# A change to a kernel

A Trainium2 kernel in Tile for eight cores. Each change is traced through the code before it is run; then its result is given, and at the end why.

## The reference

~~~python
import numpy as np
import jax
import jax.numpy as jnp
def _softmax(x, axis=-1):
    return jax.nn.softmax(x, axis=axis)
def _gelu(x):
    return jax.nn.gelu(x, approximate=True)
def _silu(x):
    return jax.nn.silu(x)
def _sigmoid(x):
    return jax.nn.sigmoid(x)
def _layernorm(x, axis=-1, eps=1e-05):
    m = jnp.mean(x, axis=axis, keepdims=True)
    v = jnp.var(x, axis=axis, keepdims=True)
    return (x - m) / jnp.sqrt(v + eps)
def _scatter_add(tgt, idx, src, axis=0):
    return tgt.at[idx].add(src)
def _segment_sum(src, seg, n):
    return jax.ops.segment_sum(src, seg, n)
kernel_name = 'mk_adj_resnorm_d2_adj_r2_6a0649'
def setup_float32(seed: int=0):
    np.random.seed(seed)
    _w = jnp.asarray
    def _rec_inputs():
        import jax
        import jax.numpy as jnp
        _gk = jax.random.key(0)
        x = -0.0002928 + 1 * jax.random.normal(jax.random.fold_in(_gk, 1), (2048, 256), jnp.float32)
        _a = jax.random.bernoulli(jax.random.fold_in(_gk, 2), 0.000976562, (2048, 2048))
        _a = jnp.logical_or(_a, jnp.swapaxes(_a, -1, -2))
        _a = jnp.logical_or(_a, jnp.eye(2048, dtype=bool))
        _af = _a.astype(jnp.float32)
        _af = _af * jax.random.uniform(jax.random.fold_in(_gk, 3), (2048, 2048), jnp.float32, 0.05, 5.41998)
        adj = _af
        return (x, adj)
    x, adj = _rec_inputs()
    def _L0_gnn_setup():
        import jax, jax.numpy as jnp
        import numpy as np
        N = 4096
        D = 256
        EPS = 1e-12
        key = jax.random.key(0)
        k1, k2 = jax.random.split(key)
        cur = jax.random.normal(k1, (N, D), dtype=jnp.float32)
        incidence_m = jax.random.normal(k2, (N, N), dtype=jnp.float32)
        return {'cur': cur, 'incidence_m': incidence_m}
    _L0_gnn_all = _L0_gnn_setup()
    _L0_gnn_in = {k: v for k, v in _L0_gnn_all.items() if k in ()}
    del _L0_gnn_all
    def _L1_gnn_setup():
        import jax, jax.numpy as jnp
        import numpy as np
        N = 3072
        D_IN = 256
        D_OUT = 256
        DENSITY = 0.005
        key = jax.random.key(0)
        ks = jax.random.split(key, 12)
        x = jax.random.normal(ks[0], (N, D_IN), dtype=jnp.float32)
        adj_a = (jax.random.uniform(ks[1], (N, N)) < DENSITY).astype(jnp.float32)
        adj_b = (jax.random.uniform(ks[2], (N, N)) < DENSITY).astype(jnp.float32)
        W_sa = jax.random.normal(ks[3], (D_IN, D_OUT), dtype=jnp.float32) * (1.414 / np.sqrt(D_IN + D_OUT))
        a_sa = jax.random.normal(ks[4], (1, 2 * D_OUT), dtype=jnp.float32) * (1.414 / np.sqrt(1 + 2 * D_OUT))
        stdv = 1.0 / np.sqrt(D_OUT)
        W_gcnb = jax.random.uniform(ks[5], (D_IN, D_OUT), minval=-stdv, maxval=stdv, dtype=jnp.float32)
        b_gcnb = jax.random.uniform(ks[6], (D_OUT,), minval=-stdv, maxval=stdv, dtype=jnp.float32)
        s = 1.0 / np.sqrt(2 * D_IN)
        Wa = jax.random.uniform(ks[7], (1, 2 * D_IN), minval=-s, maxval=s, dtype=jnp.float32)
        ba = jax.random.uniform(ks[8], (1,), minval=-s, maxval=s, dtype=jnp.float32)
        Wb = jax.random.uniform(ks[9], (1, 2 * D_IN), minval=-s, maxval=s, dtype=jnp.float32)
        bb = jax.random.uniform(ks[10], (1,), minval=-s, maxval=s, dtype=jnp.float32)
        return {'x': x, 'adj_a': adj_a, 'adj_b': adj_b, 'W_sa': W_sa, 'a_sa': a_sa, 'W_gcnb': W_gcnb, 'b_gcnb': b_gcnb, 'Wa': Wa, 'ba': ba, 'Wb': Wb, 'bb': bb}
    _L1_gnn_all = _L1_gnn_setup()
    _L1_gnn_in = {k: v for k, v in _L1_gnn_all.items() if k in ('W_sa', 'a_sa', 'W_gcnb', 'b_gcnb', 'Wa', 'ba', 'Wb', 'bb')}
    del _L1_gnn_all
    return {'x': x, 'adj': adj, 'L1_gnn_W_sa': _L1_gnn_in['W_sa'], 'L1_gnn_a_sa': _L1_gnn_in['a_sa'], 'L1_gnn_W_gcnb': _L1_gnn_in['W_gcnb'], 'L1_gnn_b_gcnb': _L1_gnn_in['b_gcnb'], 'L1_gnn_Wa': _L1_gnn_in['Wa'], 'L1_gnn_ba': _L1_gnn_in['ba'], 'L1_gnn_Wb': _L1_gnn_in['Wb'], 'L1_gnn_bb': _L1_gnn_in['bb']}
def reference_float32(x, adj, L1_gnn_W_sa, L1_gnn_a_sa, L1_gnn_W_gcnb, L1_gnn_b_gcnb, L1_gnn_Wa, L1_gnn_ba, L1_gnn_Wb, L1_gnn_bb):
    import jax
    import jax.numpy as jnp
    def _L0_gnn_ref(cur, incidence_m):
        import jax, jax.numpy as jnp
        import numpy as np
        N = 4096
        D = 256
        EPS = 1e-12
        mask = incidence_m > 0
        head = jax.lax.stop_gradient(mask.astype(incidence_m.dtype))
        head = head / jnp.maximum(jnp.sqrt(jnp.sum(head * head, axis=-1, keepdims=True)), EPS)
        inc = incidence_m + head
        edge_fea = inc @ cur
        edge_degree = jnp.sum(inc, axis=-1, keepdims=True)
        return edge_fea / edge_degree
    def _L1_gnn_ref(x, adj_a, adj_b, W_sa, a_sa, W_gcnb, b_gcnb, Wa, ba, Wb, bb):
        import jax, jax.numpy as jnp
        import numpy as np
        N = 3072
        D_IN = 256
        D_OUT = 256
        DENSITY = 0.005
        type_sum_a = adj_a @ x
        type_sum_b = adj_b @ x
        attn_a = jax.nn.sigmoid(jnp.concatenate([type_sum_a, x], axis=1) @ Wa.T + ba)
        attn_b = jax.nn.sigmoid(jnp.concatenate([type_sum_b, x], axis=1) @ Wb.T + bb)
        h = x @ W_sa
        Hd = h.shape[1]
        s_left = h @ a_sa[0, :Hd]
        s_right = h @ a_sa[0, Hd:]
        scores = s_left[:, None] + s_right[None, :]
        e = jnp.where(adj_a != 0, jnp.exp(-jax.nn.leaky_relu(scores, 0.01)), 0.0)
        attn = e / (jnp.sum(e, axis=1, keepdims=True) + 1e-05)
        x_a = attn @ h
        x_b = adj_b @ (x @ W_gcnb) + b_gcnb
        return jax.nn.sigmoid(attn_a * x_a + attn_b * x_b)
    x = _layernorm(x + _L0_gnn_ref(x, adj), axis=-1)
    x = _layernorm(x + _L1_gnn_ref(x, adj, adj, L1_gnn_W_sa, L1_gnn_a_sa, L1_gnn_W_gcnb, L1_gnn_b_gcnb, L1_gnn_Wa, L1_gnn_ba, L1_gnn_Wb, L1_gnn_bb), axis=-1)
    return x
_drawn_inputs = setup_float32
def setup_float32(seed=0):
    import zlib
    import numpy as np
    out = dict(_drawn_inputs(seed))
    spreads = {}
    factors = {'L1_gnn_a_sa': 2.986, 'L1_gnn_b_gcnb': 8.0}
    for name, (base, spread) in spreads.items():
        noise = np.random.default_rng([zlib.crc32(name.encode()), seed]).standard_normal(out[name].shape)
        drawn = base * np.exp(spread * noise) if base else spread * noise
        out[name] = jnp.asarray(drawn.astype(out[name].dtype))
    for name, factor in factors.items():
        out[name] = (out[name] * factor).astype(out[name].dtype)
    return out
def setup_inputs():
    return {k: jnp.asarray(v).astype(jnp.bfloat16) for k, v in setup_float32(0).items()}
def reference(**inputs):
    out = reference_float32(**{k: v.astype(jnp.float32) for k, v in inputs.items()})
    return jax.tree.map(lambda v: v.astype(jnp.bfloat16), out)
~~~

## The kernel

This version passes the check below.

~~~python
import math
from concourse import bass, mybir
from concourse.libnrt import PhysicalAddress, get_dma_mask_from_physical, logical_to_physical_core_id
F32 = mybir.dt.float32
BF16 = mybir.dt.bfloat16
ALU = mybir.AluOpType
ACT = mybir.ActivationFunctionType
ENG = mybir.EngineType
PSUM = bass.MemoryType.PSUM
GROUPS = [list(range(8))]
D = 256
PIECES = ((0, 0, 64), (0, 64, 128), (1, 0, 64), (1, 64, 128))
def input_shard_spec():
    return {"adj": (("core_a", "core_b", "hbm"), None)}
def kernel(tc, ins, outs):
    nc = tc.nc
    x, adj = ins["x"], ins["adj"]
    W_sa, a_sa = ins["L1_gnn_W_sa"], ins["L1_gnn_a_sa"]
    W_g, b_g = ins["L1_gnn_W_gcnb"], ins["L1_gnn_b_gcnb"]
    Wa, ba, Wb, bb = ins["L1_gnn_Wa"], ins["L1_gnn_ba"], ins["L1_gnn_Wb"], ins["L1_gnn_bb"]
    out = outs[0]
    V, S, G, T = nc.vector, nc.scalar, nc.gpsimd, nc.tensor
    AX = mybir.AxisListType.X
    with tc.tile_pool(name="c", bufs=1) as cp, tc.tile_pool(name="w", bufs=2) as wp, tc.tile_pool(
        name="ps", bufs=1, space=PSUM
    ) as pp, tc.manual_schedule(engines={ENG.PE, ENG.DVE, ENG.Activation, ENG.SP, ENG.Pool}):
        a0c = [cp.tile([128, 512], BF16, name=f"a0c{c}") for c in range(4)]
        a1h = [cp.tile([128, 1024], BF16, name=f"a1h{c}") for c in range(2)]
        a_nat = [[a[:] for a in a0c], [a1h[c // 2][:, (c % 2) * 512 : (c % 2 + 1) * 512] for c in range(4)]]
        m_nat = [[cp.tile([128, 512], BF16, name=f"m_nat{t}{c}") for c in range(4)] for t in range(2)]
        x_sb = [cp.tile([128, 4, 257], BF16, name=f"x_sb{c}") for c in range(4)]
        x_loc = cp.tile([128, 2, D], BF16, name="x_loc")
        wsa = cp.tile([128, 2, D], BF16, name="wsa")
        wsaT = cp.tile([128, 2, D], BF16, name="wsaT")
        wg = cp.tile([128, 2, 258], BF16, name="wg")
        wr2 = cp.tile([128, 2, 2], BF16, name="wr2")
        bg_row = cp.tile([1, 258], BF16, name="bg_row")
        a_row = cp.tile([1, 512], BF16, name="a_row")
        a_rep = cp.tile([128, 4, 128], BF16, name="a_rep")
        ones_m = cp.tile([128, 128], BF16, name="ones_m")
        ident = cp.tile([128, 128], BF16, name="ident")
        eps = cp.tile([128, 2], F32, name="eps")
        NH = cp.tile([128, 1], F32, name="NH")
        warm = cp.tile([128, 512], BF16, name="warm")
        dummy = cp.tile([128, 1], F32, name="dummy")
        at = cp.tile([128, 16, 256], BF16, name="at")
        nt = cp.tile([128, 16, 256], BF16, name="nt")
        edge = cp.tile([128, 16, 256], BF16, name="edge")
        eraw = cp.tile([128, 16, 256], BF16, name="eraw")
        sl_sb = cp.tile([128, 256], F32, name="sl_sb")
        et = cp.tile([128, 16, 256], BF16, name="et")
        x1p = [cp.tile([128, 258], BF16, name=f"x1p{t}") for t in range(2)]
        x1a = [cp.tile([128, 8, 130], BF16, name=f"x1a{t}") for t in range(2)]
        x1b = [cp.tile([128, 8, 128], BF16, name=f"x1b{t}") for t in range(2)]
        x1t = cp.tile([128, 2, 256], BF16, name="x1t")
        sr = [cp.tile([128, 8, 1], F32, name=f"sr{t}") for t in range(2)]
        msr = [cp.tile([128, 3, 8], F32, name=f"msr{t}") for t in range(2)]
        kmul = cp.tile([128, 3, 8], F32, name="kmul")
        th = cp.tile([128, 2, 2], F32, name="th")
        sg = cp.tile([128, 2, 2], F32, name="sg")
        isg = cp.tile([128, 2], F32, name="isg")
        den = cp.tile([128, 2], F32, name="den")
        ca = cp.tile([128, 2], F32, name="ca")
        wl_rep = cp.tile([128, 2, 128], BF16, name="wl_rep")
        pe = cp.tile([128, 2], F32, name="pe")
        uA = cp.tile([128, 2, 256], BF16, name="uA")
        e001 = cp.tile([128, 1], F32, name="e001")
        srl = cp.tile([128, 2], F32, name="srl")
        dj = cp.tile([128, 2], F32, name="dj")
        hp = [cp.tile([128, 258], BF16, name=f"hp{t}") for t in range(2)]
        hg = [cp.tile([128, 8, 258], BF16, name=f"hg{t}") for t in range(2)]
        o_loc = [cp.tile([128, D], BF16, name=f"o_loc{t}") for t in range(2)]
        og = [cp.tile([128, 8, D], BF16, name=f"og{t}") for t in range(2)]
        V.memset(warm[:], 0.0)
        for c in range(4):
            V.memset(x_sb[c][:, :, 256:257], 1.0)
        V.memset(eps[:], 1e-5)
        V.memset(NH[:], -0.5)
        for i, v in enumerate((-1.0, 1.0, -0.99)):
            V.memset(kmul[:, i, :], v)
        for t in range(2):
            V.memset(hp[t][:, 256:258], 1.0)
        V.memset(e001[:], math.exp(-0.01))
        V.memset(og[1][:], 0.0)
        xv = x.rearrange("(c q p) d -> c p q d", p=128, q=4)
        def load_a0(eng, c):
            eng.dma_start(a_nat[0][c], adj[0:128, c * 512 : (c + 1) * 512])
        def load_a1(eng, c):
            eng.dma_start(a1h[c][:], adj[128:256, c * 1024 : (c + 1) * 1024])
        def load_x(eng, c):
            eng.dma_start(x_sb[c][:, :, 0:256], xv[c])
        load_a0(nc.sync, 0)
        load_a0(S, 2)
        load_a0(nc.sync, 1)
        load_a0(S, 3)
        S.activation(dummy[:], eps[:, 0:1], ACT.Sqrt)
        load_a1(nc.sync, 0)
        load_a1(nc.sync, 1)
        load_x(nc.sync, 0)
        load_x(nc.sync, 1)
        nc.sync.dma_start(wsa[:], W_sa.rearrange("(k p) d -> p k d", p=128))
        load_x(nc.sync, 2)
        load_x(nc.sync, 3)
        pid = nc.sync.partition_id()
        nc.sync.dma_start(x_loc[:], x[bass.ds(pid * 256, 256), :].rearrange("(t p) d -> p t d", t=2))
        G.dma_start(a_row[:], a_sa[:, :])
        G.memset(ident[:], 1.0)
        G.affine_select(
            out=ident[:], in_=ident[:], pattern=[[1, 128]], compare_op=ALU.is_equal, fill=0.0, base=0,
            channel_multiplier=-1,
        )
        G.memset(ones_m[:], 1.0)
        G.memset(og[0][:], 0.0)
        coll = tc.collective(
            replica_groups=GROUPS,
            shared_outs=[x1a[0][:], x1b[0][:], x1a[1][:], x1b[1][:], hg[0][:], hg[1][:], og[0][:], og[1][:]], sems=10,
        )
        cc = coll.__enter__()
        nc.sync.dma_start(wg[:, :, 0:256], W_g.rearrange("(k p) d -> p k d", p=128))
        with nc.allow_non_contiguous_dma(reason="tiny"):
            for n, W in ((0, Wa), (1, Wb)):
                wv = W.rearrange("o (h k p) -> (o p) h k", p=128, k=2)
                nc.sync.dma_start(wg[:, :, 256 + n], wv[:, 0, :])
                nc.sync.dma_start(wr2[:, :, n], wv[:, 1, :])
            nc.sync.dma_start(bg_row[:, 0:256], b_g.rearrange("(o n) -> o n", o=1))
            nc.sync.dma_start(bg_row[:, 256:257], ba.rearrange("(o n) -> o n", o=1))
            nc.sync.dma_start(bg_row[:, 257:258], bb.rearrange("(o n) -> o n", o=1))
        def bank(name, n, dt=F32):
            return pp.tile([128, 512], dt, name=name, tag=f"b{n}")
        def warmup(n, w):
            for _ in range(n):
                T.matmul(w, warm[:, 0:128], warm[:, 0 : w.shape[-1]], start=True, stop=True, skip_group_check=True)
        trs, trs_at = {}, {}
        def a_tr(t, g, n, eng=S):
            tr = bank(f"tr{t}{g}", n)
            trs[t, g] = tr
            for q in range(4):
                T.matmul(
                    tr[:, q * 128 : (q + 1) * 128], a_nat[t][g][:, q * 128 : (q + 1) * 128], ident[:],
                    start=(q == 0), stop=(q == 3), skip_group_check=True,
                )
            js, sl = slice(4 * g, 4 * g + 4), slice(t * 128, (t + 1) * 128)
            trs_at[t, g] = lambda e: (e.copy if e is S else e.tensor_copy)(
                at[:, js, sl], tr[:].rearrange("p (q i) -> p q i", q=4)
            )
            if eng is not None:
                trs_at[t, g](eng)
        def m_tr(t, g, eng):
            tr = trs[t, g]
            for q in range(4):
                T.matmul(
                    tr[:, q * 128 : (q + 1) * 128], m_nat[t][g][:, q * 128 : (q + 1) * 128], dg[t][:],
                    start=False, stop=(q == 3), skip_group_check=True,
                )
            js, sl = slice(4 * g, 4 * g + 4), slice(t * 128, (t + 1) * 128)
            src = tr[:].rearrange("p (q i) -> p q i", q=4)
            if eng is S:
                S.copy(nt[:, js, sl], src)
            else:
                V.tensor_copy(nt[:, js, sl], src)
        def mm1(t, g):
            for q in range(4):
                j = 4 * g + q
                T.matmul(
                    acc[t][:, 0:257], nt[:, j, t * 128 : (t + 1) * 128], x_sb[g][:, q, :],
                    start=(j == 0), stop=(j == 15),
                )
        cn = [cp.tile([128, 4], F32, name=f"cn{t}") for t in range(2)]
        dg = [cp.tile([128, 128], BF16, name=f"dg{t}") for t in range(2)]
        rr = [cp.tile([128, 1], F32, name=f"rr{t}") for t in range(2)]
        def count(t, c):
            V.tensor_scalar(
                out=m_nat[t][c][:], in0=a_nat[t][c], scalar1=0.0, scalar2=0.0, op0=ALU.is_gt, op1=ALU.add,
                accum_out=cn[t][:, c : c + 1],
            )
        def ratio(t):
            cj = wp.tile([128, 4], F32, name="cj")
            cm = wp.tile([128, 1], F32, name="cm")
            V.tensor_scalar(
                out=cj[:], in0=cn[t][:], scalar1=2.5e-25, scalar2=0.0, op0=ALU.max, op1=ALU.add, accum_out=cm[:]
            )
            G.tensor_tensor(out=rr[t][:], in0=cm[:], in1=NH[:], op=ALU.pow)
        def diag(t):
            V.tensor_scalar(out=dg[t][:], in0=ident[:], scalar1=rr[t][:], scalar2=None, op0=ALU.mult)
        def big(t, g, eng=V):
            js, sl = slice(4 * g, 4 * g + 4), slice(t * 128, (t + 1) * 128)
            if eng is V:
                eng.tensor_scalar(
                    out=edge[:, js, sl], in0=at[:, js, sl], scalar1=0.0, scalar2=None, op0=ALU.not_equal
                )
            else:
                eng.tensor_scalar(
                    out=edge[:, js, sl], in0=at[:, js, sl], scalar1=0.0, scalar2=0.0, op0=ALU.is_equal,
                    op1=ALU.is_equal,
                )
        def ln1(t, fill=()):
            fill = list(fill)
            w = wp.tile([128, D], F32, name="w")
            deg = acc[t][:, 256:257]
            V.scalar_tensor_tensor(
                out=w[:], in0=x_loc[:, t, :], scalar=deg, in1=acc[t][:, 0:256], op0=ALU.mult, op1=ALU.add
            )
            e2 = wp.tile([128, 1], F32, name="e2")
            V.tensor_scalar(out=e2[:], in0=deg, scalar1=deg, scalar2=1e-5, op0=ALU.mult, op1=ALU.mult)
            st = wp.tile([128, 6], F32, name="st")
            mv = wp.tile([128, 2], F32, name="mv")
            V.bn_stats(out=st[:], in_=w[:])
            if fill:
                fill.pop(0)()
            V.bn_aggr(out=mv[:], in_=st[:])
            sd = wp.tile([128, 1], F32, name="sd")
            S.activation(sd[:], mv[:, 1:2], ACT.Sqrt, bias=e2[:])
            dot = wp.tile([128, 1], F32, name="dot")
            junk = wp.tile([128, D], F32, name="junk")
            V.scalar_tensor_tensor(
                out=junk[:], in0=w[:], scalar=mv[:, 0:1], in1=mi[:, 0:256], op0=ALU.subtract, op1=ALU.mult,
                accum_out=dot[:],
            )
            rs = wp.tile([128, 1], F32, name="rs")
            V.reciprocal(rs[:], sd[:])
            def high():
                V.tensor_scalar(out=x1p[t][:, 0:1], in0=dot[:], scalar1=rs[:], scalar2=None, op0=ALU.mult)
            if t == 0:
                high()
            V.tensor_scalar(
                out=x1p[t][:, 2:258], in0=w[:], scalar1=mv[:, 0:1], scalar2=rs[:], op0=ALU.subtract, op1=ALU.mult
            )
            if t == 1:
                high()
            V.scalar_tensor_tensor(
                out=x1p[t][:, 1:2], in0=dot[:], scalar=rs[:], in1=x1p[t][:, 0:1], op0=ALU.mult, op1=ALU.subtract
            )
        incs = {}
        def send(s, dst, src):
            incs[s] = incs.get(s, 0) + cc.remote_dma_broadcast_einops(
                dst, src, remote_sem=cc.sems[s], repeat="R p f -> S p R f"
            )
        def left_a(t):
            sl = slice(t * 128, (t + 1) * 128)
            tx = bank("tx", 5 if t == 0 else 4, BF16)
            for k in range(2):
                T.transpose(tx[:, k * 128 : (k + 1) * 128], x1p[t][:, 2 + k * 128 : 130 + k * 128], ident[:])
            (S.copy if t == 0 else V.tensor_copy)(x1t[:, :, sl], tx[:, 0:256].rearrange("p (k i) -> p k i", k=2))
        def left_b(t):
            for k in range(2):
                T.matmul(
                    sl_ps[:, t * 128 : (t + 1) * 128], wl_rep[:, k, :], x1t[:, k, t * 128 : (t + 1) * 128],
                    start=(k == 0), stop=(k == 1), skip_group_check=True,
                )
        def left_c(t):
            S.copy(sl_sb[:, t * 128 : (t + 1) * 128], sl_ps[:, t * 128 : (t + 1) * 128])
        wps = bank("wps", 0)
        warmup(4, wps[:])
        warmup(1, wps[:, 0:128])
        arp = bank("arp", 0)
        for g in (0, 2, 1, 3):
            a_tr(0, g, 1 + g)
            count(0, g)
        ratio(0)
        for b in range(4):
            T.matmul(
                arp[:, b * 128 : (b + 1) * 128], a_row[0:1, b * 128 : (b + 1) * 128], ones_m[0:1, :],
                start=(b == 0), stop=(b == 3), skip_group_check=True,
            )
        S.copy(a_rep[:], arp[:].rearrange("p (q i) -> p q i", q=4))
        count(1, 0)
        diag(0)
        big(0, 0, G)
        a_tr(1, 0, 6, eng=None)
        a_tr(1, 1, 5, eng=None)
        count(1, 1)
        count(1, 2)
        a_tr(1, 2, 7, eng=None)
        m_tr(0, 0, S)
        m_tr(0, 1, V)
        m_tr(0, 2, S)
        m_tr(0, 3, S)
        count(1, 3)
        ratio(1)
        big(0, 1, G)
        acc = [bank("acc0", 0), None]
        mm1(0, 0)
        a_tr(1, 3, 1, eng=None)
        wtp = bank("wtp", 2, BF16)
        for b in range(2):
            for k in range(2):
                T.transpose(
                    wtp[:, (2 * b + k) * 128 : (2 * b + k + 1) * 128], wsa[:, k, b * 128 : (b + 1) * 128], ident[:]
                )
        trs_at[1, 0](V)
        diag(1)
        trs_at[1, 1](V)
        S.copy(wsaT[:], wtp[:].rearrange("p (b d) -> p b d", b=2))
        trs_at[1, 2](S)
        trs_at[1, 3](S)
        big(1, 0, G)
        mm1(0, 1)
        mm1(0, 2)
        big(0, 2)
        m_tr(1, 0, V)
        mm1(0, 3)
        mi = bank("mi", 3)
        for b in range(2):
            T.matmul(mi[:, 0:256], a_rep[:, 2 + b, :], wsaT[:, b, :], start=(b == 0), stop=(b == 1))
        m_tr(1, 1, S)
        m_tr(1, 2, S)
        ln1(0)
        m_tr(1, 3, S)
        big(0, 3)
        acc[1] = bank("acc1", 6)
        mm1(1, 0)
        mm1(1, 1)
        mm1(1, 2)
        mm1(1, 3)
        send(0, x1a[0][:], x1p[0][:, 0:130])
        send(1, x1b[0][:], x1p[0][:, 130:258])
        def decay(t):
            G.tensor_tensor(out=srl[:, t : t + 1], in0=x1p[t][:, 0:1], in1=x1p[t][:, 1:2], op=ALU.add)
            G.tensor_tensor(out=dj[:, t : t + 1], in0=e001[:], in1=srl[:, t : t + 1], op=ALU.pow)
            G.tensor_copy(hp[t][:, 256:257], dj[:, t : t + 1])
        decay(0)
        phs = [None, None]
        def project(t):
            ph = phs[t] = bank("ph", 2)
            for k in range(2):
                T.matmul(
                    ph[:, 0:256], x1t[:, k, t * 128 : (t + 1) * 128], wsa[:, k, :], start=(k == 0), stop=(k == 1)
                )
        def share(t):
            if t == 0:
                S.activation(hp[t][:, 0:256], phs[t][:, 0:256], ACT.Copy, scale=dj[:, t : t + 1])
            else:
                V.tensor_scalar(
                    out=hp[t][:, 0:256], in0=phs[t][:, 0:256], scalar1=dj[:, t : t + 1], scalar2=None, op0=ALU.mult
                )
        left_a(0)
        wlp = bank("wlp", 4)
        for k in range(2):
            for b in range(2):
                T.matmul(
                    wlp[:, k * 128 : (k + 1) * 128], wsaT[:, b, k * 128 : (k + 1) * 128], a_rep[:, b, :],
                    start=(b == 0), stop=(b == 1),
                )
        S.copy(wl_rep[:], wlp[:, 0:256].rearrange("p (k d) -> p k d", k=2))
        project(0)
        sl_ps = bank("sl_ps", 5)
        left_b(0)
        fbs = [bank("fb0", 1), bank("fb1", 7)]
        for t in range(2):
            T.matmul(fbs[t][:, 0:258], ones_m[0:1, :], bg_row[:], start=True, stop=False, skip_group_check=True)
        UA = bank("UA", 0)
        def xs(t, r, k):
            return x1a[t][:, r, 2:130] if k == 0 else x1b[t][:, r, :]
        def mma(t, k):
            for r in range(8):
                T.matmul(
                    UA[:, k * 256 : (k + 1) * 256], xs(t, r, k), at[:, 2 * r + t, :],
                    start=(t == 0 and r == 0 and k == 0), stop=(t == 1 and r == 7), skip_group_check=True,
                )
        opened = set()
        def mme(t, h, rs, stop=False):
            for r in rs:
                T.matmul(
                    UE[h][:, 0:257], et[:, 2 * r + t, h * 128 : (h + 1) * 128], hg[t][:, r, 0:257],
                    start=h not in opened, stop=stop and r == rs[-1], skip_group_check=True,
                )
                opened.add(h)
        def escale(t):
            G.tensor_tensor(out=sr[t][:], in0=x1a[t][:, :, 0:1], in1=x1a[t][:, :, 1:2], op=ALU.add)
            G.tensor_tensor(
                out=msr[t][:], in0=kmul[:], in1=sr[t][:].rearrange("p r o -> p o r").to_broadcast([128, 3, 8]),
                op=ALU.mult,
            )
        def eexp(t, r):
            j = 2 * r + t
            S.activation(eraw[:, j, :], sl_sb[:], ACT.Exp, bias=msr[t][:, 2, r : r + 1], scale=-0.99)
        def emin(t, r, n=1):
            js = slice(2 * r + t, 2 * (r + n - 1) + t + 1, 2)
            V.tensor_tensor(out=et[:, js, :], in0=eraw[:, js, :], in1=edge[:, js, :], op=ALU.min)
        scs = {}
        def esum(t, r):
            sc = scs[t, r] = wp.tile([128, 2, 256], F32, name="sc2", bufs=3)
            for q in range(2):
                V.tensor_scalar(
                    out=sc[:, q, :], in0=sl_sb[:], scalar1=msr[t][:, 0, r + q : r + q + 1],
                    scalar2=msr[t][:, 1, r + q : r + q + 1], op0=ALU.max, op1=ALU.add,
                )
        def esum_pool(t, r):
            sc = scs[t, r] = wp.tile([128, 2, 256], F32, name="sc2", bufs=3)
            G.tensor_tensor(
                out=sc[:], in0=sl_sb[:].rearrange("p (o i) -> p o i", o=1).to_broadcast([128, 2, 256]),
                in1=sr[t][:, r : r + 2, :].to_broadcast([128, 2, 256]), op=ALU.add,
            )
        def eexp2(t, r):
            js = slice(2 * r + t, 2 * r + t + 3, 2)
            S.activation(eraw[:, js, :], scs[t, r][:], ACT.Exp, scale=-0.99)
        def emul(t, r):
            js = slice(2 * r + t, 2 * r + t + 3, 2)
            G.tensor_tensor(out=et[:, js, :], in0=eraw[:, js, :], in1=edge[:, js, :], op=ALU.mult)
        for i, ap in ((0, x1a[0]), (1, x1b[0])):
            cc.wait_inc(cc.sems[i], incs[i], acquire=[ap[:]])
        mma(0, 0)
        escale(0)
        left_c(0)
        ln1(1)
        share(0)
        S.activation(dummy[:], eps[:, 0:1], ACT.Exp)
        send(3, x1a[1][:], x1p[1][:, 0:130])
        send(4, x1b[1][:], x1p[1][:, 130:258])
        send(2, hg[0][:], hp[0][:])
        decay(1)
        def mma_k1(rs):
            for r in rs:
                T.matmul(
                    UA[:, 256:512], xs(0, r, 1), at[:, 2 * r, :], start=False, stop=False, skip_group_check=True,
                )
        left_a(1)
        mma_k1(range(0, 3))
        big(1, 1)
        big(1, 2)
        big(1, 3)
        left_b(1)
        left_c(1)
        project(1)
        for i, ap in ((3, x1a[1]), (4, x1b[1]), (2, hg[0])):
            cc.wait_inc(cc.sems[i], incs[i], acquire=[ap[:]])
        mma_k1(range(3, 8))
        slc = bank("slc", 3)
        for t in range(2):
            for k in range(2):
                T.matmul(
                    slc[:, t : t + 1], x1t[:, k, t * 128 : (t + 1) * 128], wl_rep[:, k, 0:1],
                    start=(t == 0 and k == 0), stop=(k == 1), skip_group_check=True,
                )
        for t in range(2):
            for k in range(2):
                T.matmul(
                    fbs[t][:, 256:258], x1t[:, k, t * 128 : (t + 1) * 128], wr2[:, k, :], start=False, stop=False,
                    skip_group_check=True,
                )
        mma(1, 0)
        mma(1, 1)
        UE = [bank("UE0", 6), bank("UE1", 4)]
        esum_pool(0, 2)
        share(1)
        send(5, hg[1][:], hp[1][:])
        cc.wait_inc(cc.sems[5], incs[5], acquire=[hg[1][:]])
        escale(1)
        eexp(0, 0)
        eexp(0, 1)
        esum(0, 4)
        eexp2(0, 4)
        emul(0, 4)
        emin(0, 0, 2)
        eexp2(0, 2)
        esum(0, 6)
        eexp2(0, 6)
        emul(0, 6)
        esum(1, 4)
        emin(0, 2, 2)
        eexp(1, 0)
        eexp(1, 1)
        eexp2(1, 4)
        emul(1, 4)
        esum(1, 6)
        S.activation(pe[:], slc[:, 0:2], ACT.Exp, scale=0.01)
        V.tensor_copy(uA[:], UA[:].rearrange("p (k i) -> p k i", k=2))
        emin(1, 0, 2)
        eexp(1, 2)
        eexp2(1, 6)
        emin(1, 2)
        eexp(1, 3)
        emin(1, 6, 2)
        emin(1, 3)
        mme(0, 0, (0, 1, 4, 5, 2, 3))
        mme(0, 1, (0, 1, 4, 5, 2, 3))
        mme(0, 0, (6, 7))
        for t in range(2):
            sl = slice(t * 128, (t + 1) * 128)
            for k in range(2):
                T.matmul(
                    fbs[t][:, 0:258], uA[:, k, sl], wg[:, k, :], start=False, stop=(k == 1), skip_group_check=True
                )
        mme(1, 0, (0, 1, 2))
        mme(0, 1, (6, 7))
        mme(1, 0, (4, 5, 6, 7, 3), stop=True)
        mme(1, 1, (0, 1, 2, 4, 5, 6, 7, 3), stop=True)
        for t in range(2):
            S.activation(th[:, t, :], fbs[t][:, 256:258], ACT.Tanh, scale=0.5)
        V.tensor_scalar(out=pe[:], in0=pe[:], scalar1=1e-5, scalar2=None, op0=ALU.mult)
        V.tensor_scalar(out=sg[:], in0=th[:], scalar1=0.5, scalar2=0.5, op0=ALU.mult, op1=ALU.add)
        V.tensor_scalar(out=isg[:], in0=sg[:, :, 0], scalar1=1e-15, scalar2=0.5, op0=ALU.max, op1=ALU.mult)
        t1s = []
        def other(t):
            t1 = wp.tile([128, D], F32, name="t1")
            V.tensor_scalar(
                out=t1[:], in0=fbs[t][:, 0:256], scalar1=sg[:, t, 1:2], scalar2=0.5, op0=ALU.mult, op1=ALU.mult
            )
            t1s.append(t1)
        other(0)
        V.reciprocal(isg[:], isg[:])
        y2s, mvs, rss = [None, None], [None, None], [None, None]
        def weight(t):
            V.scalar_tensor_tensor(
                out=den[:, t : t + 1], in0=UE[t][:, 256:257], scalar=pe[:, t : t + 1], in1=isg[:, t : t + 1],
                op0=ALU.add, op1=ALU.mult,
            )
            V.reciprocal(ca[:, t : t + 1], den[:, t : t + 1])
        def mix(t):
            t2 = wp.tile([128, D], F32, name="t2")
            V.scalar_tensor_tensor(
                out=t2[:], in0=t1s[t][:], scalar=den[:, t : t + 1], in1=UE[t][:, 0:256], op0=ALU.mult, op1=ALU.add
            )
            y2s[t] = t2
        def gate(t):
            t3 = wp.tile([128, D], F32, name="t3")
            S.activation(t3[:], y2s[t][:], ACT.Tanh, scale=ca[:, t : t + 1])
            y2s[t] = t3
        def residual(t):
            y2 = wp.tile([128, D], F32, name="y2")
            V.scalar_tensor_tensor(
                out=y2[:], in0=y2s[t][:], scalar=0.5, in1=x1p[t][:, 2:258], op0=ALU.mult, op1=ALU.add
            )
            y2s[t] = y2
        def moments(t):
            st = wp.tile([128, 6], F32, name="st2")
            mvs[t] = wp.tile([128, 2], F32, name="mv2")
            V.bn_stats(out=st[:], in_=y2s[t][:])
            if t == 1:
                finish(0)
            V.bn_aggr(out=mvs[t][:], in_=st[:])
            rss[t] = wp.tile([128, 1], F32, name="rs2")
            if t == 0:
                v = wp.tile([128, 1], F32, name="v2")
                V.tensor_scalar(out=v[:], in0=mvs[t][:, 1:2], scalar1=1e-5, scalar2=None, op0=ALU.add)
                G.tensor_tensor(out=rss[t][:], in0=v[:], in1=NH[:], op=ALU.pow)
            else:
                sd = wp.tile([128, 1], F32, name="sd2")
                S.activation(sd[:], mvs[t][:, 1:2], ACT.Sqrt, bias=eps[:, 0:1])
                def late():
                    V.reciprocal(rss[t][:], sd[:])
                return late
        def finish(t):
            V.tensor_scalar(
                out=o_loc[t][:], in0=y2s[t][:], scalar1=mvs[t][:, 0:1], scalar2=rss[t][:], op0=ALU.subtract,
                op1=ALU.mult,
            )
        weight(0)
        mix(0)
        gate(0)
        other(1)
        weight(1)
        residual(0)
        mix(1)
        gate(1)
        S.activation(dummy[:], eps[:, 0:1], ACT.Sqrt)
        moments(0)
        residual(1)
        moments(1)()
        finish(1)
        for arm in tc.SwitchCoreId([ENG.Pool]):
            me = arm.logical % 8
            dst = logical_to_physical_core_id(arm.logical - me, arm.node_id_4, trn_type="TRN2")
            pa = PhysicalAddress.from_phys(dst, node_id=arm.node_id_4)
            mask = get_dma_mask_from_physical(arm.pa.phys % 128, dst)
            for i, (t, lo, hi) in enumerate(PIECES):
                cc.remote_dma(
                    og[t][lo:hi, me, :], o_loc[t][lo:hi, :], remote_sem=cc.sems[6 + i], pid=pa.pnc,
                    routing_id=pa.rid, dma_engine_mask=mask,
                )
            if me == 0:
                total = 0
                for r in range(8):
                    src = logical_to_physical_core_id(arm.logical - me + r, arm.node_id_4, trn_type="TRN2")
                    total += bin(get_dma_mask_from_physical(src, dst)).count("1")
                for i, (t, lo, hi) in enumerate(PIECES):
                    cc.wait_inc(cc.sems[6 + i], total, acquire=[og[t][lo:hi]])
        coll.__exit__(None, None, None)
        ov = out.rearrange("(r t p) d -> t p r d", p=128, t=2)
        for t, lo, hi in PIECES:
            nc.sync.dma_start(ov[t][lo:hi], og[t][lo:hi])
~~~

## The check

Each version is built for the chip and then run in the instruction-level simulator with its race detector on. The run must end, and the outputs must be finite and agree with the reference within bounds. A version can fail by a data race, a semaphore race, a deadlock, NaN or inf, wrong values, a read of memory that it has not written, or a refusal by the build. The simulator fills memory that was never written with NaN and refuses most reads of bytes that still belong to an earlier tile. Tile gives a tile its slot at its first write; tiles of one tag take their slots in the order in which the code first writes them, while other ready work may be reordered; a deadlock over slots is found when the kernel is built.

## Change 1, to the kernel above

~~~diff
--- before.py
+++ after.py
@@ -1,4 +1,3 @@
-import math
 from concourse import bass, mybir
 from concourse.libnrt import PhysicalAddress, get_dma_mask_from_physical, logical_to_physical_core_id
 F32 = mybir.dt.float32
@@ -53,19 +52,17 @@
         x1a = [cp.tile([128, 8, 130], BF16, name=f"x1a{t}") for t in range(2)]
         x1b = [cp.tile([128, 8, 128], BF16, name=f"x1b{t}") for t in range(2)]
         x1t = cp.tile([128, 2, 256], BF16, name="x1t")
-        sr = [cp.tile([128, 8, 1], F32, name=f"sr{t}") for t in range(2)]
-        msr = [cp.tile([128, 3, 8], F32, name=f"msr{t}") for t in range(2)]
-        kmul = cp.tile([128, 3, 8], F32, name="kmul")
+        sr = [x1a[t][:, :, 0:2].bitcast(F32) for t in range(2)]
+        msr = [cp.tile([128, 8, 1], F32, name=f"msr{t}") for t in range(2)]
         th = cp.tile([128, 2, 2], F32, name="th")
         sg = cp.tile([128, 2, 2], F32, name="sg")
+        sgb = cp.tile([128, 2], F32, name="sgb")
         isg = cp.tile([128, 2], F32, name="isg")
         den = cp.tile([128, 2], F32, name="den")
         ca = cp.tile([128, 2], F32, name="ca")
         wl_rep = cp.tile([128, 2, 128], BF16, name="wl_rep")
         pe = cp.tile([128, 2], F32, name="pe")
         uA = cp.tile([128, 2, 256], BF16, name="uA")
-        e001 = cp.tile([128, 1], F32, name="e001")
-        srl = cp.tile([128, 2], F32, name="srl")
         dj = cp.tile([128, 2], F32, name="dj")
         hp = [cp.tile([128, 258], BF16, name=f"hp{t}") for t in range(2)]
         hg = [cp.tile([128, 8, 258], BF16, name=f"hg{t}") for t in range(2)]
@@ -76,11 +73,8 @@
             V.memset(x_sb[c][:, :, 256:257], 1.0)
         V.memset(eps[:], 1e-5)
         V.memset(NH[:], -0.5)
-        for i, v in enumerate((-1.0, 1.0, -0.99)):
-            V.memset(kmul[:, i, :], v)
         for t in range(2):
             V.memset(hp[t][:, 256:258], 1.0)
-        V.memset(e001[:], math.exp(-0.01))
         V.memset(og[1][:], 0.0)
         xv = x.rearrange("(c q p) d -> c p q d", p=128, q=4)
         def load_a0(eng, c):
@@ -93,7 +87,7 @@
         load_a0(S, 2)
         load_a0(nc.sync, 1)
         load_a0(S, 3)
-        S.activation(dummy[:], eps[:, 0:1], ACT.Sqrt)
+        S.preload_act_table_set("natural_log_exp_and_others")
         load_a1(nc.sync, 0)
         load_a1(nc.sync, 1)
         load_x(nc.sync, 0)
@@ -165,6 +159,7 @@
                     acc[t][:, 0:257], nt[:, j, t * 128 : (t + 1) * 128], x_sb[g][:, q, :],
                     start=(j == 0), stop=(j == 15),
                 )
+        srl = [x1p[t][:, 0:2].bitcast(F32) for t in range(2)]
         cn = [cp.tile([128, 4], F32, name=f"cn{t}") for t in range(2)]
         dg = [cp.tile([128, 128], BF16, name=f"dg{t}") for t in range(2)]
         rr = [cp.tile([128, 1], F32, name=f"rr{t}") for t in range(2)]
@@ -208,28 +203,20 @@
             if fill:
                 fill.pop(0)()
             V.bn_aggr(out=mv[:], in_=st[:])
-            sd = wp.tile([128, 1], F32, name="sd")
-            S.activation(sd[:], mv[:, 1:2], ACT.Sqrt, bias=e2[:])
+            lv = wp.tile([128, 1], F32, name="lv")
+            rs = wp.tile([128, 1], F32, name="rs")
+            S.activation(lv[:], mv[:, 1:2], ACT.Ln, bias=e2[:])
+            S.activation(rs[:], lv[:], ACT.Exp, scale=-0.5)
             dot = wp.tile([128, 1], F32, name="dot")
             junk = wp.tile([128, D], F32, name="junk")
             V.scalar_tensor_tensor(
                 out=junk[:], in0=w[:], scalar=mv[:, 0:1], in1=mi[:, 0:256], op0=ALU.subtract, op1=ALU.mult,
                 accum_out=dot[:],
             )
-            rs = wp.tile([128, 1], F32, name="rs")
-            V.reciprocal(rs[:], sd[:])
-            def high():
-                V.tensor_scalar(out=x1p[t][:, 0:1], in0=dot[:], scalar1=rs[:], scalar2=None, op0=ALU.mult)
-            if t == 0:
-                high()
             V.tensor_scalar(
                 out=x1p[t][:, 2:258], in0=w[:], scalar1=mv[:, 0:1], scalar2=rs[:], op0=ALU.subtract, op1=ALU.mult
             )
-            if t == 1:
-                high()
-            V.scalar_tensor_tensor(
-                out=x1p[t][:, 1:2], in0=dot[:], scalar=rs[:], in1=x1p[t][:, 0:1], op0=ALU.mult, op1=ALU.subtract
-            )
+            V.tensor_scalar(out=srl[t], in0=dot[:], scalar1=rs[:], scalar2=None, op0=ALU.mult)
         incs = {}
         def send(s, dst, src):
             incs[s] = incs.get(s, 0) + cc.remote_dma_broadcast_einops(
@@ -315,10 +302,8 @@
         send(0, x1a[0][:], x1p[0][:, 0:130])
         send(1, x1b[0][:], x1p[0][:, 130:258])
         def decay(t):
-            G.tensor_tensor(out=srl[:, t : t + 1], in0=x1p[t][:, 0:1], in1=x1p[t][:, 1:2], op=ALU.add)
-            G.tensor_tensor(out=dj[:, t : t + 1], in0=e001[:], in1=srl[:, t : t + 1], op=ALU.pow)
-            G.tensor_copy(hp[t][:, 256:257], dj[:, t : t + 1])
-        decay(0)
+            S.activation(dj[:, t : t + 1], srl[t], ACT.Exp, scale=-0.01)
+            S.activation(hp[t][:, 256:257], srl[t], ACT.Exp, scale=-0.01)
         phs = [None, None]
         def project(t):
             ph = phs[t] = bank("ph", 2)
@@ -327,12 +312,7 @@
                     ph[:, 0:256], x1t[:, k, t * 128 : (t + 1) * 128], wsa[:, k, :], start=(k == 0), stop=(k == 1)
                 )
         def share(t):
-            if t == 0:
-                S.activation(hp[t][:, 0:256], phs[t][:, 0:256], ACT.Copy, scale=dj[:, t : t + 1])
-            else:
-                V.tensor_scalar(
-                    out=hp[t][:, 0:256], in0=phs[t][:, 0:256], scalar1=dj[:, t : t + 1], scalar2=None, op0=ALU.mult
-                )
+            S.activation(hp[t][:, 0:256], phs[t][:, 0:256], ACT.Copy, scale=dj[:, t : t + 1])
         left_a(0)
         wlp = bank("wlp", 4)
         for k in range(2):
@@ -342,12 +322,13 @@
                     start=(b == 0), stop=(b == 1),
                 )
         S.copy(wl_rep[:], wlp[:, 0:256].rearrange("p (k d) -> p k d", k=2))
+        decay(0)
+        fbs = [bank("fb0", 1), bank("fb1", 7)]
+        for t in range(2):
+            T.matmul(fbs[t][:, 0:258], ones_m[0:1, :], bg_row[:], start=True, stop=False, skip_group_check=True)
         project(0)
         sl_ps = bank("sl_ps", 5)
         left_b(0)
-        fbs = [bank("fb0", 1), bank("fb1", 7)]
-        for t in range(2):
-            T.matmul(fbs[t][:, 0:258], ones_m[0:1, :], bg_row[:], start=True, stop=False, skip_group_check=True)
         UA = bank("UA", 0)
         def xs(t, r, k):
             return x1a[t][:, r, 2:130] if k == 0 else x1b[t][:, r, :]
@@ -366,56 +347,53 @@
                 )
                 opened.add(h)
         def escale(t):
-            G.tensor_tensor(out=sr[t][:], in0=x1a[t][:, :, 0:1], in1=x1a[t][:, :, 1:2], op=ALU.add)
-            G.tensor_tensor(
-                out=msr[t][:], in0=kmul[:], in1=sr[t][:].rearrange("p r o -> p o r").to_broadcast([128, 3, 8]),
-                op=ALU.mult,
-            )
-        def eexp(t, r):
+            G.tensor_scalar(out=msr[t][:], in0=sr[t], scalar1=-0.99, scalar2=None, op0=ALU.mult)
+        def eexp(t, r, lo=0, hi=256):
             j = 2 * r + t
-            S.activation(eraw[:, j, :], sl_sb[:], ACT.Exp, bias=msr[t][:, 2, r : r + 1], scale=-0.99)
-        def emin(t, r, n=1):
+            S.activation(eraw[:, j, lo:hi], sl_sb[:, lo:hi], ACT.Exp, bias=msr[t][:, r, :], scale=-0.99)
+        def emin(t, r, n=1, lo=0, hi=256):
             js = slice(2 * r + t, 2 * (r + n - 1) + t + 1, 2)
-            V.tensor_tensor(out=et[:, js, :], in0=eraw[:, js, :], in1=edge[:, js, :], op=ALU.min)
+            V.tensor_tensor(out=et[:, js, lo:hi], in0=eraw[:, js, lo:hi], in1=edge[:, js, lo:hi], op=ALU.min)
         scs = {}
         def esum(t, r):
             sc = scs[t, r] = wp.tile([128, 2, 256], F32, name="sc2", bufs=3)
             for q in range(2):
                 V.tensor_scalar(
-                    out=sc[:, q, :], in0=sl_sb[:], scalar1=msr[t][:, 0, r + q : r + q + 1],
-                    scalar2=msr[t][:, 1, r + q : r + q + 1], op0=ALU.max, op1=ALU.add,
-                )
-        def esum_pool(t, r):
-            sc = scs[t, r] = wp.tile([128, 2, 256], F32, name="sc2", bufs=3)
+                    out=sc[:, q, :], in0=sl_sb[:], scalar1=sr[t][:, r + q, :], scalar2=0.0, op0=ALU.add, op1=ALU.max
+                )
+        def esum_pool(t, r, n, lo, hi):
+            sc = scs[t, r] = wp.tile([128, n, hi - lo], F32, name="sc4", bufs=1)
             G.tensor_tensor(
-                out=sc[:], in0=sl_sb[:].rearrange("p (o i) -> p o i", o=1).to_broadcast([128, 2, 256]),
-                in1=sr[t][:, r : r + 2, :].to_broadcast([128, 2, 256]), op=ALU.add,
-            )
-        def eexp2(t, r):
-            js = slice(2 * r + t, 2 * r + t + 3, 2)
-            S.activation(eraw[:, js, :], scs[t, r][:], ACT.Exp, scale=-0.99)
+                out=sc[:], in0=sl_sb[:, lo:hi].rearrange("p (o i) -> p o i", o=1).to_broadcast([128, n, hi - lo]),
+                in1=sr[t][:, r : r + n, :].to_broadcast([128, n, hi - lo]), op=ALU.add,
+            )
+        def eexp2(t, r, n=2, lo=0, hi=256):
+            js = slice(2 * r + t, 2 * (r + n - 1) + t + 1, 2)
+            S.activation(eraw[:, js, lo:hi], scs[t, r][:], ACT.Exp, scale=-0.99)
         def emul(t, r):
             js = slice(2 * r + t, 2 * r + t + 3, 2)
             G.tensor_tensor(out=et[:, js, :], in0=eraw[:, js, :], in1=edge[:, js, :], op=ALU.mult)
         for i, ap in ((0, x1a[0]), (1, x1b[0])):
             cc.wait_inc(cc.sems[i], incs[i], acquire=[ap[:]])
-        mma(0, 0)
+        def mma_k(t, k, rs):
+            for r in rs:
+                T.matmul(
+                    UA[:, k * 256 : (k + 1) * 256], xs(t, r, k), at[:, 2 * r + t, :],
+                    start=(t == 0 and r == 0 and k == 0), stop=(t == 1 and r == 7), skip_group_check=True,
+                )
+        mma_k(0, 0, range(0, 5))
         escale(0)
+        ln1(1)
         left_c(0)
-        ln1(1)
+        for r in range(4):
+            eexp(0, r, 0, 128)
         share(0)
-        S.activation(dummy[:], eps[:, 0:1], ACT.Exp)
+        decay(1)
         send(3, x1a[1][:], x1p[1][:, 0:130])
         send(4, x1b[1][:], x1p[1][:, 130:258])
         send(2, hg[0][:], hp[0][:])
-        decay(1)
-        def mma_k1(rs):
-            for r in rs:
-                T.matmul(
-                    UA[:, 256:512], xs(0, r, 1), at[:, 2 * r, :], start=False, stop=False, skip_group_check=True,
-                )
         left_a(1)
-        mma_k1(range(0, 3))
+        mma_k(0, 0, range(5, 8))
         big(1, 1)
         big(1, 2)
         big(1, 3)
@@ -424,7 +402,7 @@
         project(1)
         for i, ap in ((3, x1a[1]), (4, x1b[1]), (2, hg[0])):
             cc.wait_inc(cc.sems[i], incs[i], acquire=[ap[:]])
-        mma_k1(range(3, 8))
+        mma_k(0, 1, range(0, 8))
         slc = bank("slc", 3)
         for t in range(2):
             for k in range(2):
@@ -441,64 +419,65 @@
         mma(1, 0)
         mma(1, 1)
         UE = [bank("UE0", 6), bank("UE1", 4)]
-        esum_pool(0, 2)
+        emin(0, 0, 4, 0, 128)
+        esum_pool(0, 0, 4, 128, 256)
         share(1)
         send(5, hg[1][:], hp[1][:])
         cc.wait_inc(cc.sems[5], incs[5], acquire=[hg[1][:]])
         escale(1)
-        eexp(0, 0)
-        eexp(0, 1)
         esum(0, 4)
         eexp2(0, 4)
         emul(0, 4)
-        emin(0, 0, 2)
-        eexp2(0, 2)
         esum(0, 6)
+        eexp2(0, 0, 4, 128, 256)
         eexp2(0, 6)
         emul(0, 6)
         esum(1, 4)
-        emin(0, 2, 2)
+        emin(0, 0, 4, 128, 256)
+        esum(1, 6)
         eexp(1, 0)
         eexp(1, 1)
         eexp2(1, 4)
         emul(1, 4)
-        esum(1, 6)
+        emin(1, 0, 2)
         S.activation(pe[:], slc[:, 0:2], ACT.Exp, scale=0.01)
         V.tensor_copy(uA[:], UA[:].rearrange("p (k i) -> p k i", k=2))
-        emin(1, 0, 2)
         eexp(1, 2)
+        eexp(1, 3)
         eexp2(1, 6)
-        emin(1, 2)
-        eexp(1, 3)
+        emin(1, 2, 2)
         emin(1, 6, 2)
-        emin(1, 3)
-        mme(0, 0, (0, 1, 4, 5, 2, 3))
-        mme(0, 1, (0, 1, 4, 5, 2, 3))
-        mme(0, 0, (6, 7))
+        mme(0, 0, (0, 1, 2, 3, 4, 5, 6, 7))
+        mme(0, 1, (0, 1, 2, 3))
         for t in range(2):
             sl = slice(t * 128, (t + 1) * 128)
             for k in range(2):
                 T.matmul(
                     fbs[t][:, 0:258], uA[:, k, sl], wg[:, k, :], start=False, stop=(k == 1), skip_group_check=True
                 )
-        mme(1, 0, (0, 1, 2))
-        mme(0, 1, (6, 7))
-        mme(1, 0, (4, 5, 6, 7, 3), stop=True)
-        mme(1, 1, (0, 1, 2, 4, 5, 6, 7, 3), stop=True)
+        mme(1, 0, (0, 1, 4, 5, 2, 3, 6, 7), stop=True)
+        mme(0, 1, (4, 5, 6, 7))
+        mme(1, 1, (0, 1, 4, 5, 2, 3, 6, 7), stop=True)
         for t in range(2):
-            S.activation(th[:, t, :], fbs[t][:, 256:258], ACT.Tanh, scale=0.5)
+            S.activation(th[:, t, :], fbs[t][:, 256:258], ACT.Exp, scale=-1.0)
+        S.activation(dummy[:], eps[:, 0:1], ACT.Tanh)
         V.tensor_scalar(out=pe[:], in0=pe[:], scalar1=1e-5, scalar2=None, op0=ALU.mult)
-        V.tensor_scalar(out=sg[:], in0=th[:], scalar1=0.5, scalar2=0.5, op0=ALU.mult, op1=ALU.add)
-        V.tensor_scalar(out=isg[:], in0=sg[:, :, 0], scalar1=1e-15, scalar2=0.5, op0=ALU.max, op1=ALU.mult)
-        t1s = []
+        V.tensor_scalar(out=sg[:], in0=th[:], scalar1=1e15, scalar2=1.0, op0=ALU.min, op1=ALU.add)
+        V.reciprocal(sgb[:], sg[:, :, 1])
+        V.tensor_scalar(out=isg[:], in0=sg[:, :, 0], scalar1=2.0, scalar2=None, op0=ALU.mult)
+        t1s = [wp.tile([128, D], F32, name=f"t1{t}") for t in range(2)]
         def other(t):
-            t1 = wp.tile([128, D], F32, name="t1")
-            V.tensor_scalar(
-                out=t1[:], in0=fbs[t][:, 0:256], scalar1=sg[:, t, 1:2], scalar2=0.5, op0=ALU.mult, op1=ALU.mult
-            )
-            t1s.append(t1)
+            if t == 0:
+                V.tensor_scalar(
+                    out=t1s[t][:], in0=fbs[t][:, 0:256], scalar1=sgb[:, t : t + 1], scalar2=0.5, op0=ALU.mult,
+                    op1=ALU.mult,
+                )
+            else:
+                V.tensor_scalar(
+                    out=t1s[t][:], in0=fbs[t][:, 0:256], scalar1=sgb[:, t : t + 1], scalar2=0.5, op0=ALU.mult,
+                    op1=ALU.mult,
+                )
         other(0)
-        V.reciprocal(isg[:], isg[:])
         y2s, mvs, rss = [None, None], [None, None], [None, None]
         def weight(t):
             V.scalar_tensor_tensor(
~~~

### Trace

**Step 1. The hunks in order.**
- `math` import, `kmul`, `e001` and the `srl` tile go. `sr[t]` becomes `x1a[t][:, :, 0:2].bitcast(F32)`, `msr` becomes [128,8,1], and `sgb` [128,2] is new.
- The dummy `Sqrt` becomes `S.preload_act_table_set(...)`.
- `srl[t]` becomes an fp32 view of `x1p[t][:, 0:2]`.
- `ln1` takes its reciprocal root by `Ln` then `Exp`, and writes one fp32 score instead of two bf16 halves.
- `decay` and `share` run on S only. `decay(0)` moves behind the `wl_rep` copy, and the `fbs` openings (banks 1, 7) move before `project(0)`.
- `escale`, `eexp`, `emin`, `esum`, `esum_pool` and `eexp2` change shapes. Tag `sc4` is new with one slot.
- `mma(0, 0)` and `mma_k1` become `mma_k`. The order of exponentials and of `mme` changes.
- The gates use `Exp` with scale -1. `t1s` is made up front.

**Step 2. Are the bitcast views aligned, and whose bytes are they?**
An `x1a` row is 130 × 2 = 260 bytes, so r=0, 3, 7 start at 0, 780, 1820, all multiples of 4. The view is [128,8,1] with a step of 65 fp32. `x1p[t][:, 0:2]` starts at byte 0. The Trainium skill asks that an operand start at a multiple of its element size, which holds.
The writer is `V.tensor_scalar(out=srl[t], ...)` in `ln1(t)`. The transport is `send(0, x1a[0][:], x1p[0][:, 0:130])` or send 3, which copies bf16 to bf16 with no cast. The reads follow `cc.wait_inc(... acquire=[ap[:]])`. Four bytes travel unchanged, and the matmul operand `x1a[t][:, r, 2:130]` skips them.

**Step 3. Can the low half look like NaN?**
As bf16, the low 16 bits of an fp32 value have an all-ones exponent about once in 256, so a few of 2048 scores will. Every arithmetic reader uses the fp32 view (`escale`, `esum`, `esum_pool`, `decay`); the only bf16 consumer is a DMA. Arithmetic never sees it. Whether the simulator inspects DMA payloads for NaN is not printed, so this stays a residual risk.

**Step 4. `ln1` mathematics and order.**
`lv = Ln(var + e2)`, `rs = Exp(-0.5 lv)` gives (var + e2)^-0.5, as sqrt plus reciprocal did. `e2` is deg²·1e-5 and the variance of 256 distinct values is positive, so the log is finite. S executes the two in order through the `lv` tile and V's normalisation reads `rs`, all plain tile dependencies. `lv` and `rs` are first written once per t, two slots each. `high()` has no remaining caller.

**Step 5. `decay` and `share`.**
The old value was e001^srl = exp(-0.01·srl), and the new one is `Exp, scale=-0.01`. It is written both to `dj` and to `hp[t][:, 256:257]`, after the memset of 256:258. `hp[t][:, 257]` stays 1.0, so send 2 and send 5 carry only written bytes. `share(1)` with a pointer scale on S is the form `share(0)` already had. Legal.

**Step 6. PSUM slots.**
- Banks 1 and 7 held `tr13` and `tr12`. Their last readers are the S copies in `m_tr(1,3,S)` and `m_tr(1,2,S)`, earlier in S order than anything that waits on `fbs`.
- Bank 2 goes `wtp`, `ph`(0), `ph`(1). The second `ph` waits for `share(0)`, which S reaches after `ln1(1)`, `left_c(0)` and four `eexp`. None of these needs `project(1)`.
- Bank 5 goes `tx`, `sl_ps`; `left_c(0)` moved later but still precedes `left_b(1)` in the code.
- Banks 3, 4 and 6 are retaken after `mi`, `tx`(1) and `acc1` were read by V.
- In bank 0, `UA` follows `acc0`. The start flag falls at t=0, r=0, k=0, the first matmul there. The skill's PSUM page says the later group's clear bits make its first write overwrite, so columns 256:512 begin cleanly in `mma_k(0, 1, range(0, 8))`. Ranges 0–4 and 5–7 cover k=0 once each.

**Step 7. Does any engine order form a cycle, locally or between cores?**
S before `share(0)` now holds `eexp(0, r, 0, 128)` for r=0..3. These need `msr[0]` from Pool's `escale(0)`, which needs sem 0. Every core issues sends 0 and 1 before the waits on sems 0 and 1, and the data they carry come only from `ln1(0)`. So S proceeds, then `share(0)`, `decay(1)`, sends 3, 4, 2, then the waits for them. Send 5 needs `share(1)`, hence `project(1)`, hence V's `x1t` copy after `ln1(1)`. No arrow runs backwards, and the increments per semaphore are still counted in `incs`.

**Step 8. The slots `sc2` and `sc4`.**
`esum` is first written for (0,4), (0,6), (1,4), (1,6). The fourth takes the first's slot, free after `eexp2(0, 4)`. On V, `emin(0, 0, 4, 128, 256)` stands before `esum(1, 6)`; it needs `eexp2(0, 0, 4, 128, 256)`, which needs `esum_pool` on Pool, which needs `left_c(1)`. S reaches that `eexp2` after `eexp2(0, 4)`, which needs only `esum(0, 4)`. Pool's `esum_pool` precedes `emul(0, 4)`. No cycle closes, and `sc4` has a single tile.

**Step 9. Indices of the edge weights.**
For n=4, r=0, t=0 the slice is (0,7,2): blocks 0,2,4,6, against `sc4` shape [128,4,128]. For (1,6) with n=2 it is 13,15. For t=0, r 0–3 get their low half from `eexp` and first `emin`, and their high half from `eexp2` and second `emin`; 4–7 come by `emul`. For t=1, 0,1 and 2,3 and 6,7 come by `emin`, 4,5 by `emul`. The `mme` lists cover r=0..7 once for each of four (t,h), and each half opens at its first matmul. `edge` for the columns 128:256 is written by `big(1, ...)` earlier on V and Pool.

**Step 10. Does the new form of the clamp change values?**
`esum` gives max(sl+sr, 0), equal to max(sl,-sr)+sr. `esum_pool` has no clamp, but its blocks end in `emin` against 0 or 1, which caps exp(-0.99s) at 1. The `emul` blocks (0,4), (0,6), (1,4) all come from clamped `esum`. Equal.

**Step 11. Gates.**
`th` = exp(-z), `sg` = 1 + min(th, 1e15) = 1/sigmoid. `sgb` is the reciprocal of column 1, `isg` = 2·sg of column 0, formerly 1/(0.5·sigmoid). The same numbers reach `weight` and `other`. `other(0)` depends on both `th` reads through `sg`, so S and V do not meet in an `fbs` bank. `t1s` grows SBUF by about 2 KiB, far from the limit.

**Step 12. Other new names.**
`preload_act_table_set` names a set that holds exp and ln, per the skill's ScalarE page. Its definition is not printed. Later `Tanh` and `Sqrt` each have an early dummy; correctness does not rest on those.

**Step 13. Weighing.**
No ordering, index or value fault was found. The riskiest access is the fp32 view in `x1a`, closed by the 260-byte row and the acquire over `x1a[t]`. A payload check on the raw low halves would show as NaN, and the unseen preload call is the other remainder. The forecast is a pass.

Verdict before the run: it passes the check (chance of passing: 77 in 100).

### Result

The version produced NaN or inf.

~~~text
concourse.bass_interp.WorkerFailure: Worker process crashed during simulation: 7 (exit code 1)
Worker 7 raised bass_rust.NonfiniteError: x1p0_143 has 1 nan elements, 0.006009615384615385%
~~~

## Trying a fix

Step 3 left this as a residual risk. In `x1p0_143`, one NaN at 0.006009615384615385% means one of 16640 = 128 × 130 elements: send 0's bf16 source, whose column 0 is the score's low half. Sends 0 and 3 must read and write fp32 views.

~~~diff
--- before.py
+++ after.py
@@ -300,5 +300,5 @@
         mm1(1, 2)
         mm1(1, 3)
-        send(0, x1a[0][:], x1p[0][:, 0:130])
+        send(0, x1a[0][:].bitcast(F32), x1p[0][:, 0:130].bitcast(F32))
         send(1, x1b[0][:], x1p[0][:, 130:258])
         def decay(t):
@@ -390,5 +390,5 @@
         share(0)
         decay(1)
-        send(3, x1a[1][:], x1p[1][:, 0:130])
+        send(3, x1a[1][:].bitcast(F32), x1p[1][:, 0:130].bitcast(F32))
         send(4, x1b[1][:], x1p[1][:, 130:258])
         send(2, hg[0][:], hp[0][:])
~~~

Each row becomes 65 fp32 words on both sides, moving the same 260 bytes. Word 0 is the finite score; every other word has a finite bf16 value in its high half, so none is NaN. Row steps of 258 and 1040 bf16 elements are even, and increments come from the call's return. The remaining risks are a transport that rejects a recast shared buffer, and a later fault that this stop hid. Chance of passing: 80 in 100.

The patched version passed the check.

The run confirms that `bitcast(F32)` on sends 0 and 3 ends the NaN report; the patched version was not run on a chip. Bytes and order stay as they were, so the patch only quiets the check and gives up nothing. The cause's "must read and write fp32 views" is too strong: two bf16 parts, as before the change, would also do. No run tested the send 3 hunk or the destination views alone.

## Why change 1 failed

The deciding rule is that a DMA's source is tested for NaN in the operand's dtype. It is read from the message's element count and from the passing run. Before the change columns 0 and 1 held two genuine bf16 numbers, the score's high part and its remainder, so the same bf16 sends were finite.

Only the simulator's check objects: the copy has no cast, and every arithmetic reader takes the fp32 view.

The trace in hindsight. Step 3 reached the cause and dropped it. It counted the all-ones exponents, then wrote "Arithmetic never sees it" and left the payload check as a "residual risk" because that check "is not printed". The printed list of failures names "NaN or inf" without limiting it to the outputs, so nothing printed excused a send's payload.

The step's own count settled the odds: 2048 scores over 256 is about eight expected hits over the eight cores and both `t`, so meeting none was very unlikely. Step 5 looked at the payload of sends 2 and 5 for written bytes but did not ask what sends 0 and 3 hold when read as bf16. Step 13 named the payload, but it wrongly called the fp32 view in `x1a` the riskiest access, and it still forecast a pass.

The passing run of the patched version shows no second fault.

To carry over. When a change stores an fp32 value through a bitcast view of a bf16 tile, check every DMA or send that still reads those columns as bf16. The low halves hit an all-ones exponent about once in 256, and the simulator tests a send's source in the operand's dtype.
